# A change to a kernel

A Trainium2 kernel in raw Bass. Each change is traced through the code before it is run; then its result is given, and at the end why.

## The inputs

From the reference program:

~~~python
kernel_name = 'mk_cond_resid_d4_seqx_r4_5d671f'
~~~

The reference program's inputs, by name, type and shape:

~~~text
x: float32 [128, 64, 1024]
cond_128: float32 [128, 128]
fside_S_0: float32 [64]
L0_cond_weight: float32 [64, 16, 9]
L0_cond_c_weight: float32 [64, 128]
L1_cond_W0: float32 [128, 128]
L1_cond_b0: float32 [128]
L1_cond_W1: float32 [128, 128]
L1_cond_b1: float32 [128]
L1_cond_W2: float32 [128, 8]
L1_cond_b2: float32 [8]
L1_cond_weight: float32 [8, 64, 64, 1]
L1_cond_bias_k: float32 [8, 64]
L2_cond_W0: float32 [128, 128]
L2_cond_b0: float32 [128]
L2_cond_W1: float32 [128, 128]
L2_cond_b1: float32 [128]
L2_cond_W2: float32 [128, 8]
L2_cond_b2: float32 [8]
L2_cond_weight: float32 [8, 64, 64, 1]
L2_cond_bias_k: float32 [8, 64]
L3_cond_W0: float32 [128, 128]
L3_cond_b0: float32 [128]
L3_cond_W1: float32 [128, 128]
L3_cond_b1: float32 [128]
L3_cond_W2: float32 [128, 8]
L3_cond_b2: float32 [8]
L3_cond_weight: float32 [8, 64, 64, 1]
L3_cond_bias_k: float32 [8, 64]
~~~

## The kernel

This version passes the check below. Lines that stand in the diff are not repeated here, as marked.

~~~python
from contextlib import ExitStack
import numpy as np
import concourse.bass as bass
from concourse import mybir
F32 = mybir.dt.float32
F32R = mybir.dt.float32r
ALU = mybir.AluOpType
ACT = mybir.ActivationFunctionType
AX_X = mybir.AxisListType.X
B, C, L = 128, 64, 1024
G, CG = 4, 16
TAPS, PAD = 9, 4
# ... lines 13 to 18 stand in the diff
D = 128
K = 8
KR = K + 1
PARTS = 4
NL = 3
N = S * J
NH = C // 2
# ... lines 26 to 45 stand in the diff
        def sem(name):
            return ctx.enter_context(nc.semaphore(name))
# ... lines 48 to 70 stand in the diff
        recip = sb("recip", [B, NL])
        att = sb("att", [B, NL, K])
        att_pad = sb("att_pad", [B, NL, 128], F32R)
        att_parts = att_pad[:, :, 0:PARTS * KR].rearrange("b n (t k) -> b n t k", t=PARTS)
        att_t = sb("att_t", [128, NL, B], F32R)
        vrow = sb("vrow", [B, C])
# ... lines 77 to 89 stand in the diff
        a21_dup = sb("a21_dup", [128, 2, PR, G, 2, CG])
# ... lines 91 to 98 stand in the diff
        x_in = [sem("x_in0"), sem("x_in1")]
        stored = [sem("stored0"), sem("stored1")]
        ones_set, toep_set, zeros_set = sem("ones_set"), sem("toep_set"), sem("zeros_set")
        hid1_ps, hid1_set, hid2_ps, hid2_set = sem("hid1_ps"), sem("hid1_set"), sem("hid2_ps"), sem("hid2_set")
        c0_ps, c0_set = sem("c0_ps"), sem("c0_set")
        logit_ps, centred, exp_set, att_set = sem("logit_ps"), sem("centred"), sem("exp_set"), sem("att_set")
        softmax_chain, bias_chain = sem("softmax_chain"), sem("bias_chain")
# ... lines 106 to 126 stand in the diff
        block = ctx.enter_context(nc.Block())
        @block.sync
        def _(sp):
            def load(q, par):
                sp.dma_start(x_sb[:, par].rearrange("p g s j -> p (g s j)"),
                             x_h[bass.ds(q * 128, 128), :]).then_inc(x_in[par], 16)
            def store(q, par):
                sp.wait_ge(out_act, 2 * q + 2)
# ... lines 135 to 167 stand in the diff
            pool.wait_ge(parts_zero, 1)
            nc.gpsimd.memset(att_parts[:, :, 0::2, K:KR].bitcast(F32), 1.0).then_inc(parts_zero, 1)
# ... lines 170 to 219 stand in the diff
                              start=True, stop=True)
# ... lines 221 to 226 stand in the diff
                              a21_dup[:, par, pr].rearrange("p g r i -> p (g r i)"), a3_diag[:, par, pr, :],
                              start=True, stop=True)
# ... lines 229 to 236 stand in the diff
                v_hi, v_lo = y_hi[:, par, :, s, :], y_lo[:, par, :, s, :]
                o = mix_ps[s % 2][:, :].rearrange("p (h j) -> p h j", h=QP)
                mm(o, m_hi, v_hi, start=True, stop=False)
                mm(o, m_lo, v_hi, start=False, stop=False)
                mm(o, m_hi, v_lo, start=False, stop=True).then_inc(mix_done, 1)
            pe.wait_ge(net_in, 32)
            pe.wait_ge(ones_set, 2)
            for n in range(NL):
                last = mm(bank[4][:, B * n:B * n + B], w0[:, n, :], cond, start=True, stop=True)
            last.then_inc(hid1_ps, 1)
# ... lines 247 to 266 stand in the diff
                    pe.wait_ge(c0_set, 2)
                else:
                    pe.wait_ge(vcol_set, n)
                mm(bank[5][:, :], vcol[:], mixrow[:, n, :], start=True, stop=True).then_inc(prod_ps, 1)
            def bias_turn(n):
                pe.wait_ge(vrow_set, n + 1)
# ... lines 273 to 282 stand in the diff
            for t in range(NTAB):
                n, c = divmod(t, TG)
                if t >= len(t_bank):
                    pe.wait_ge(tab_act, t - len(t_bank) + 1)
                    pe.wait_ge(tab_dve, dve_banks(t - len(t_bank) + 1))
                for i in range(NG):
# ... lines 289 to 298 stand in the diff
                    bias_products(1)
                if t == BIAS_TURNS[1]:
                    bias_turn(1)
                if t == BIAS_PRODUCTS[1]:
                    bias_products(2)
# ... lines 304 to 309 stand in the diff
            mix(0, 0, 0)
            pe.wait_ge(vcol_set, NL)
            mix(0, 0, 1)
# ... lines 313 to 337 stand in the diff
                for pr in range(PR):
                    src = pair_ps[:, C * pr:C * pr + C].rearrange("p (g o i) -> p g o i", g=G, o=1)
                    nc.scalar.activation(a21_dup[:, par, pr], src.to_broadcast([128, G, 2, CG]),
                                         ACT.Copy).then_inc(a21_set, 1)
            def mix_high(q, par):
                act.wait_ge(mixf_set, 2 * q + 2)
                nc.scalar.activation(mix_hi[:, par].rearrange("p s n -> p (s n)"),
                                     mix_f[:].rearrange("p a r o -> p (a r o)"), ACT.Copy).then_inc(mixhi_set, 1)
            def finish(q, it, par, s):
                act.wait_ge(mix_done, 4 * q + s + 1)
                if s == 0:
                    wait(act, stored[par], 16 * it)
                nc.scalar.activation(out_sb[:, par, s, :], mix_ps[s % 2][:, :], ACT.Identity,
                                     bias=beta[:, bass.ds(S * q + s, 1)]).then_inc(out_act, 1)
            act.wait_ge(hid1_ps, 1)
# ... lines 353 to 373 stand in the diff
                for half in range(1 if shared(t) else 2):
                    src = t_bank[t % 3][C * half:C * half + C, :].rearrange("m (i p h) -> m p i h", i=NG, h=2)
                    at = NH * half + NG * c
                    for h in range(2):
                        last = nc.scalar.activation(table[n][C * h:C * h + C, :, at:at + NG],
                                                    src[:, :, :, h], ACT.Copy)
                last.then_inc(tab_act, 1)
# ... lines 381 to 426 stand in the diff
                for r in range(2):
                    nc.vector.tensor_scalar(mix_f[:, :, r, :], src, parity[:, r:r + 1], None,
                                            ALU.mult).then_inc(mixf_set, 1)
            def mix_low(q, par):
                dve.wait_ge(mixhi_set, q + 1)
                nc.vector.tensor_tensor(mix_lo[:, par].rearrange("p s n -> p (s n)"),
                                        mix_f[:].rearrange("p a r o -> p (a r o)"),
                                        mix_hi[:, par].rearrange("p s n -> p (s n)").bitcast(F32),
                                        ALU.subtract).then_inc(mixlo_set, 1)
            def finish(q, it, par, s):
                dve.wait_ge(mix_done, 4 * q + s + 1)
                if s == 1:
                    wait(dve, stored[par], 16 * it)
                nc.vector.tensor_scalar(out_sb[:, par, s, :], mix_ps[s % 2][:, :],
                                        beta[:, bass.ds(S * q + s, 1)], None, ALU.add).then_inc(out_dve, 1)
            def bias_sum(n):
                dve.wait_ge(prod_ps, n + 1)
                if n == 0:
                    dve.wait_ge(att_set, 1)
                for k in range(K):
                    if n + k:
                        dve.wait_ge(bias_chain, n * K + k)
                    ins = nc.vector.scalar_tensor_tensor(
                        out=vrow[:], in0=bank[5][:, C * k:C * k + C], scalar=att[:, n, k:k + 1], in1=vrow[:],
                        op0=ALU.mult, op1=ALU.add).then_inc(bias_chain, 1)
                dve.wait_ge(bias_chain, n * K + K)
                if n < NL - 1:
                    nc.vector.tensor_copy(top[:, 0:1], vrow[:, 0:1]).then_inc(vrow_set, 1)
# ... lines 455 to 474 stand in the diff
            dve.wait_ge(softmax_chain, 1)
            nc.vector.tensor_tensor(expo[:], logits, top[:].unsqueeze(2).to_broadcast([B, NL, K]),
                                    ALU.subtract).then_inc(centred, 1)
            dve.wait_ge(exp_set, 1)
            nc.vector.tensor_reduce(total[:], expo[:], AX_X, ALU.add).then_inc(softmax_chain, 1)
            dve.wait_ge(softmax_chain, 2)
            nc.vector.reciprocal(recip[:], total[:]).then_inc(softmax_chain, 1)
            dve.wait_ge(softmax_chain, 3)
            nc.vector.tensor_tensor(att[:], expo[:], recip[:].unsqueeze(2).to_broadcast([B, NL, K]),
                                    ALU.mult).then_inc(att_set, 1)
            dve.wait_ge(parts_zero, 2)
            dve.wait_ge(att_set, 1)
            twice = att[:].unsqueeze(2).to_broadcast([B, NL, 2, K])
            high = att_parts[:, :, 0::2, 0:K]
            nc.vector.tensor_copy(high, twice).then_inc(parts_set, 1)
# ... lines 490 to 499 stand in the diff
                src = t_bank[t % 3][C:2 * C, :].rearrange("m (i p h) -> m p i h", i=NG, h=2)
                at = NH + NG * c
                for h in range(2):
                    last = nc.vector.tensor_copy(table[n][C * h:C * h + C, :, at:at + NG], src[:, :, :, h])
                last.then_inc(tab_dve, 1)
            t_bank = [bank[4], bank[6], bank[7]]
# ... lines 506 to 561 stand in the diff
    eye = np.eye(C, dtype=f)
    def table_rows(w, m_is_out):
        w = np.concatenate([w, eye[None]])
        w = w if m_is_out else w.transpose(0, 2, 1)
        return w.reshape(KR, C, 2, NH).transpose(0, 3, 2, 1)
    def pack(parts, widths):
        parts = [np.asarray(parts[n]).reshape(-1, w) for n, w in widths.items()]
        rows = max(len(p) for p in parts)
        return np.concatenate([np.pad(p, ((0, rows - len(p)), (0, 0))) for p in parts], 1)
    ws = [a[p + "weight"].reshape(K, C, C) for p in mixes]
    net = {
        "cond": a["cond_128"].T,
        "w0": np.stack([a[p + "W0"] for p in mixes], 1),
        "w1": np.stack([a[p + "W1"] for p in mixes], 1),
        "w2": np.stack([a[p + "W2"] for p in mixes], 1),
# ... lines 577 to 589 stand in the diff
                                  biask[None]]),
        "mats": np.stack([table_rows(w, n == 0) for n, w in enumerate(ws)], 1).reshape(KR * CH, CW),
    }
    nc = bacc.Bacc("TRN2", target_bir_lowering=False, num_devices=1)
    sent, args = {}, []
    for name, v in arrays.items():
        v = np.ascontiguousarray(v)
        sent[f"in_{name}"] = v
        args.append(nc.dram_tensor(f"in_{name}", v.shape, mybir.dt.from_np(v.dtype), kind="ExternalInput").ap())
    args.append(nc.dram_tensor("out", (NQ * 128, S * QP * J), F32, kind="ExternalOutput").ap())
    cond_resid_kernel(nc, *args)
    got = run_bass_kernel_spmd(nc, [sent], core_ids=[0]).results[0]["out"]
    return got.reshape(NQ, G, 2, CG, S, QP, J).transpose(0, 4, 1, 3, 6, 5, 2).reshape(B, C, L)
~~~

## The check

Each version is built for the chip and then run in the instruction-level simulator with its race detector on. The run must end, and the outputs must be finite and agree with the reference within bounds. A version can fail by a data race, a semaphore race, a deadlock, NaN or inf, wrong values, a read of memory that it has not written, or a refusal by the build. The simulator fills memory that was never written with NaN and refuses most reads of bytes that still belong to an earlier tile.

## Change 1, to the kernel above

~~~diff
--- before.py
+++ after.py
@@ -13,6 +13,7 @@
 PH = 8
 J = L // PH
 QP = PH // 2
+JX = J + 1
 S = 4
 NQ = B // S
 PR = S // 2
@@ -26,20 +27,22 @@
 NG = 4
 TG = NH // NG
 NTAB = NL * TG
-BIAS_TURNS = (6, 14)
-BIAS_PRODUCTS = (8, 16)
+BIAS_TURNS = (5, 13)
+BIAS_PRODUCTS = (7, 15)
+CONV_AFTER = {3: (1, 0), 6: (1, 1), 9: (1, 2), 12: (1, 3), 16: (2, 0), 20: (2, 1)}
 CH = 12
 CW = NL * NH * 2 * C // CH
-NET = dict(cond=B, w0=NL * D, b01=2 * NL, cw=C, fcol=1, w1=NL * D, w2=NL * K, ident=128, parity=2)
+NET = dict(cond=B, w0=NL * D, b01=2 * NL, cw=C, fcol=1, w1=NL * D, w2=NL * K)
+KEPT = dict(ident=128, parity=2)
 ROW = dict(frow=C, b2=NL * K)
-TOEP = dict(toep=2 * G * QP * 32, eye_tap=QP * 32)
+TOEP = dict(toep=2 * G * 128, eye_tap=2 * 128)
 def columns(tile, widths):
     out, at = {}, 0
     for name, n in widths.items():
         out[name] = tile[:, at:at + n]
         at += n
     return out
-def cond_resid_kernel(nc, x_h, net_h, row_h, toep_h, mixrow_h, mats_h, out_h):
+def cond_resid_kernel(nc, x_h, net_h, kept_h, row_h, toep_h, mixrow_h, mats_h, out_h):
     with ExitStack() as ctx:
         def sb(name, shape, dt=F32):
             return ctx.enter_context(nc.sbuf_tensor(name, shape, dt))
@@ -48,23 +51,23 @@
         bank = [ctx.enter_context(nc.psum_tensor(f"bank{i}", [128, 512], F32)) for i in range(8)]
         conv_ps, mix_ps = bank[0:4], bank[4:6]
         pair_ps, comp_ps = bank[6], bank[7]
-        net = sb("net", [128, sum(NET.values())])
+        table = [sb(f"table{n}", [128, B // 2, C]) for n in range(NL)]
+        early = columns(table[2][:].rearrange("p b c -> p (b c)"), dict(net=sum(NET.values()), mixrow=NL * K * C))
+        net = early["net"]
+        mixrow = early["mixrow"][0:C + 1].rearrange("p (n m) -> p n m", n=NL)
+        kept = sb("kept", [128, sum(KEPT.values())])
         row = sb("row", [1, sum(ROW.values())])
-        toep_all = sb("toep_all", [128, sum(TOEP.values())])
         part = columns(net, NET)
-        cond, cw, ident, parity = part["cond"], part["cw"], part["ident"], part["parity"]
+        cond, cw = part["cond"], part["cw"]
+        ident, parity = columns(kept, KEPT).values()
         w0, w1, w2 = (part[n].rearrange("p (n m) -> p n m", n=NL) for n in ("w0", "w1", "w2"))
         b01 = part["b01"].rearrange("p (t n) -> p t n", t=2)
         fcol = part["fcol"][0:C, :]
         frow, b2 = columns(row, ROW).values()
-        toep, eye_tap = columns(toep_all, TOEP).values()
-        toep = toep.rearrange("p (d g h m) -> p d g h m", d=2, g=G, h=QP)
-        mixrow = sb("mixrow", [C + 1, NL, K * C])
-        mats_hi = sb("mats_hi", [KR * CH, CW], F32R)
+        toep_hi = sb("toep_hi", [128, 2, G, 128], F32R)
+        toep_lo = sb("toep_lo", [128, 2, G, 128], F32R)
         mixtab = sb("mixtab", [128, NL, NH, 2 * C], F32R)
         ones = sb("ones", [1, B])
-        hid1 = sb("hid1", [D, NL, B])
-        hid2 = sb("hid2", [D, NL, B])
         top = sb("top", [B, NL])
         expo = sb("expo", [B, NL, K])
         total = sb("total", [B, NL])
@@ -77,13 +80,20 @@
         vcol = sb("vcol", [C + 1, B])
         vdup = sb("vdup", [B, G, 2, CG])
         beta = sb("beta", [128, B])
-        table = [sb(f"table{n}", [128, B // 2, C]) for n in range(NL)]
-        x_sb = sb("x_sb", [128, 2, G, S, J])
+        x_sb = sb("x_sb", [128, 2, G, S, JX])
+        x_hi = sb("x_hi", [128, 2, G, S, JX], F32R)
+        x_lo = sb("x_lo", [128, 2, G, S, JX], F32R)
+        conv_sb = sb("conv_sb", [128, 2, G, N])
+        out_sb = sb("out_sb", [128, 2, S, QP * J])
+        y_sb, y_hi, y_lo = (mixtab[:, n].rearrange("p (r h s) j -> p r h s j", r=2, h=QP) for n in range(NL))
+        y_sb = y_sb.bitcast(F32)
         mats = x_sb[:, 1].rearrange("p g s j -> p (g s j)")[0:KR * CH, 0:CW]
-        y_hi = sb("y_hi", [128, 2, QP, S, J], F32R)
-        y_lo = sb("y_lo", [128, 2, QP, S, J], F32R)
-        out_sb = sb("out_sb", [128, 2, S, QP * J])
+        mats_hi = conv_sb[:, 1].rearrange("p g n -> p (g n)")[0:KR * CH, 0:CW].bitcast(F32R)
         mats_lo = out_sb[:, 0].rearrange("p s n -> p (s n)")[0:KR * CH, 0:CW].bitcast(F32R)
+        second = columns(out_sb[:, 1].rearrange("p s n -> p (s n)"), dict(TOEP, hid1=NL * B, hid2=NL * B))
+        toep, eye_tap = second["toep"], second["eye_tap"]
+        toep_all = out_sb[:, 1].rearrange("p s n -> p (s n)")[:, 0:sum(TOEP.values())]
+        hid1, hid2 = (second[n].rearrange("p (n b) -> p n b", n=NL) for n in ("hid1", "hid2"))
         a1_pair = sb("a1_pair", [128, 2, PR, C])
         a2_diag = sb("a2_diag", [128, 2, PR, 2 * C])
         a3_diag = sb("a3_diag", [128, 2, PR, 2 * C])
@@ -91,8 +101,8 @@
         mix_f = sb("mix_f", [128, S * G, 2, CG])
         mix_hi = sb("mix_hi", [128, 2, S, 128], F32R)
         mix_lo = sb("mix_lo", [128, 2, S, 128], F32R)
-        net_in, toep_in, mats_in, mixrow_in, tab_in = (
-            sem(n) for n in ("net_in", "toep_in", "mats_in", "mixrow_in", "tab_in"))
+        net_in, kept_in, toep_in, mats_in, mixrow_in, tab_in = (
+            sem(n) for n in ("net_in", "kept_in", "toep_in", "mats_in", "mixrow_in", "tab_in"))
         mats_hi_set, mats_lo_set, parts_zero, parts_set = (
             sem(n) for n in ("mats_hi_set", "mats_lo_set", "parts_zero", "parts_set"))
         mixtab_zero = sem("mixtab_zero")
@@ -106,21 +116,18 @@
         att_t_ps, att_t_set = sem("att_t_ps"), sem("att_t_set")
         prod_ps, vrow_set, vcol_ps, vcol_set = sem("prod_ps"), sem("vrow_set"), sem("vcol_ps"), sem("vcol_set")
         tab_ps, tab_act, tab_dve = sem("tab_ps"), sem("tab_act"), sem("tab_dve")
-        conv_done, hi_done, lo_done = sem("conv_done"), sem("hi_done"), sem("lo_done")
+        toep_hi_set, toep_lo_set = sem("toep_hi_set"), sem("toep_lo_set")
+        xhi_set, xlo_set, conv_done, conv_out = (sem(n) for n in ("xhi_set", "xlo_set", "conv_done", "conv_out"))
+        moved = [sem("moved0"), sem("moved1")]
+        yhi_set, ylo_set, a3_in = sem("yhi_set"), sem("ylo_set"), sem("a3_in")
         pair_in, a21_ps, a21_set, comp_done = sem("pair_in"), sem("a21_ps"), sem("a21_set"), sem("comp_done")
         mixf_set, mixhi_set, mixlo_set = sem("mixf_set"), sem("mixhi_set"), sem("mixlo_set")
         mix_done, out_act, out_dve = sem("mix_done"), sem("out_act"), sem("out_dve")
         def shared(t):
-            return t % 3 != 2
+            return t % 4 != 3
         def dve_banks(t):
             return sum(shared(u) for u in range(t))
         PEEL = 4
-        def steps(eng, step, first=0, last=NQ):
-            for q in range(first, PEEL):
-                step(q, q // 2, q % 2)
-            with eng.Fori(PEEL // 2, last // 2) as it:
-                for par in range(2):
-                    step(2 * it + par, it, par)
         def wait(eng, s, value):
             if not isinstance(value, int) or value > 0:
                 eng.wait_ge(s, value)
@@ -135,33 +142,57 @@
                 sp.wait_ge(out_dve, 2 * q + 2)
                 sp.dma_start(out_h[bass.ds(q * 128, 128), :],
                              out_sb[:, par].rearrange("p s n -> p (s n)")).then_inc(stored[par], 16)
-            sp.dma_start(net[:], net_h).then_inc(net_in, 16)
+            def move(q, par, g):
+                if g == 0:
+                    wait(sp, ylo_set, q - 1)
+                sp.wait_ge(conv_out, 4 * q + g + 1)
+                sp.dma_start(y_sb[32 * g:32 * g + 32, par].rearrange("p h s j -> p h (s j)"),
+                             conv_sb[:, par, g, :]).then_inc(moved[par], 16)
+            sp.dma_start(net, net_h).then_inc(net_in, 16)
+            sp.dma_start(kept[:], kept_h).then_inc(kept_in, 16)
             sp.dma_start(row[:], row_h).then_inc(net_in, 16)
-            sp.dma_start(toep_all[:], toep_h).then_inc(toep_in, 16)
+            sp.dma_start(toep_all, toep_h).then_inc(toep_in, 16)
+            sp.dma_start(mats, mats_h).then_inc(mats_in, 16)
             load(0, 0)
-            sp.dma_start(mats, mats_h).then_inc(mats_in, 16)
-            sp.dma_start(mixrow[:], mixrow_h).then_inc(mixrow_in, 16)
+            sp.dma_start(mixrow, mixrow_h).then_inc(mixrow_in, 16)
             sp.wait_ge(mixtab_zero, 2)
-            sp.wait_ge(zeros_set, 4)
-            for i, (src, ready) in enumerate(((mats_hi[:], mats_hi_set), (mats_lo, mats_lo_set))):
+            for i, (src, ready) in enumerate(((mats_hi, mats_hi_set), (mats_lo, mats_lo_set))):
                 sp.wait_ge(ready, 1)
                 for j in range(2):
                     rows = slice(KR * (2 * i + j), KR * (2 * i + j + 1))
                     dst = mixtab[rows].rearrange("k n c m -> k (n c m)").rearrange("k (c n) -> k c n", c=CH)
                     sp.dma_start(dst.bitcast(F32), src.bitcast(F32)).then_inc(tab_in, 16)
             load(1, 1)
-            def step(q, it, par):
-                sp.wait_ge(conv_done, 4 * q + 4)
-                load(q + 2, par)
-                if not isinstance(q, int) or q > 0:
-                    store(q - 1, 1 - par)
-            steps(sp, step, 0, NQ - 2)
+            sp.wait_ge(xhi_set, 1)
+            sp.wait_ge(xlo_set, 1)
+            load(2, 0)
+            sp.wait_ge(tab_ps, TG)
+            for g in range(G):
+                move(0, 0, g)
+            def step(q, par):
+                if not isinstance(q, int) or q + 2 < NQ:
+                    sp.wait_ge(xhi_set, q + 1)
+                    sp.wait_ge(xlo_set, q + 1)
+                    load(q + 2, par)
+                move(q, par, 0)
+                if not isinstance(q, int) or q >= 3:
+                    store(q - 3, 1 - par)
+                for g in range(1, G):
+                    move(q, par, g)
+            for q in range(1, PEEL):
+                step(q, q % 2)
+            with sp.Fori(PEEL // 2, NQ // 2 - 1) as it:
+                step(2 * it, 0)
+                step(2 * it + 1, 1)
+            step(NQ - 2, 0)
+            step(NQ - 1, 1)
             for q in range(NQ - 3, NQ):
                 store(q, q % 2)
             for par in range(2):
                 sp.wait_ge(stored[par], 16 * (NQ // 2))
         @block.gpsimd
         def _(pool):
+            nc.gpsimd.memset(mixtab[:, 1:].bitcast(F32), 0.0).then_inc(mixtab_zero, 1)
             nc.gpsimd.memset(ones[:], 1.0).then_inc(ones_set, 1)
             nc.gpsimd.memset(vcol[:], 1.0).then_inc(ones_set, 1)
             nc.gpsimd.memset(att_pad[:].bitcast(F32), 0.0).then_inc(parts_zero, 1)
@@ -170,50 +201,59 @@
             nc.gpsimd.memset(a2_diag[:], 0.0).then_inc(zeros_set, 1)
             nc.gpsimd.memset(a3_diag[:], 0.0).then_inc(zeros_set, 1)
             pool.wait_ge(zeros_set, 2)
-            nc.gpsimd.memset(mixtab[C // 2:C, 1:].bitcast(F32), 0.0).then_inc(zeros_set, 1)
-            pool.wait_ge(zeros_set, 3)
-            nc.gpsimd.memset(mixtab[C:, 1:].bitcast(F32), 0.0).then_inc(zeros_set, 1)
-            pool.wait_ge(zeros_set, 4)
-            pool.wait_ge(tab_act, NTAB)
-            pool.wait_ge(tab_dve, dve_banks(NTAB))
-            def step(q, it, par):
+            def lower_mats(q, par):
                 wait(pool, a21_ps, q - 1)
+                wait(pool, a3_in, 2 * q if not isinstance(q, int) or q > 1 else 0)
+                here = bass.ds(PR * q, PR)
+                wait(pool, pair_in, 3 * q)
+                nc.gpsimd.tensor_copy(a1_pair[:, par], table[0][:, here, :]).then_inc(pair_in, 1)
+                for h in range(2):
+                    rows = slice(C * h, C * h + C)
+                    pool.wait_ge(pair_in, 3 * q + h + 1)
+                    nc.gpsimd.tensor_copy(a2_diag[rows, par, :, C * h:C * h + C],
+                                          table[1][rows, here, :]).then_inc(pair_in, 1)
+            def upper_mats(q, par):
                 wait(pool, comp_done, q - 1)
+                pool.wait_ge(pair_in, 3 * q + 3)
                 here = bass.ds(PR * q, PR)
-                wait(pool, pair_in, 5 * q)
-                n = 0
-                nc.gpsimd.tensor_copy(a1_pair[:, par], table[0][:, here, :]).then_inc(pair_in, 1)
-                for t, diag in ((table[1], a2_diag), (table[2], a3_diag)):
-                    for h in range(2):
-                        rows = slice(C * h, C * h + C)
-                        pool.wait_ge(pair_in, 5 * q + n + 1)
-                        n += 1
-                        nc.gpsimd.tensor_copy(diag[rows, par, :, C * h:C * h + C],
-                                              t[rows, here, :]).then_inc(pair_in, 1)
-            steps(pool, step)
+                for h in range(2):
+                    rows = slice(C * h, C * h + C)
+                    wait(pool, a3_in, 2 * q + h)
+                    nc.gpsimd.tensor_copy(a3_diag[rows, par, :, C * h:C * h + C],
+                                          table[2][rows, here, :]).then_inc(a3_in, 1)
+            def tables_full(t):
+                pool.wait_ge(tab_act, t)
+                pool.wait_ge(tab_dve, dve_banks(t))
+            tables_full(2 * TG)
+            lower_mats(0, 0)
+            lower_mats(1, 1)
+            pool.wait_ge(pair_in, 6)
+            tables_full(NTAB)
+            upper_mats(0, 0)
+            upper_mats(1, 1)
+            def step(q, par):
+                lower_mats(q, par)
+                upper_mats(q, par)
+            for q in range(2, PEEL):
+                step(q, q % 2)
+            with pool.Fori(PEEL // 2, NQ // 2) as it:
+                step(2 * it, 0)
+                step(2 * it + 1, 1)
         @block.tensor
         def _(pe):
             mm = nc.tensor.matmul
-            def conv_own(q, it, par, qp):
-                if qp == 0:
-                    pe.wait_ge(x_in[par], 16 * it + 16)
-                wait(pe, hi_done, 4 * q + qp - 3)
-                wait(pe, lo_done, 4 * q + qp - 3)
-                for g in range(G):
-                    mm(conv_ps[qp][32 * g:32 * g + 32, :], toep[:, 0, g, qp, :],
-                       x_sb[:, par, g].rearrange("p s j -> p (s j)"), start=True, stop=False)
-            def conv_next(par, qp):
-                o = conv_ps[qp][:, :].rearrange("p (s j) -> p s j", s=S)
-                src, dst = (slice(0, J - 1), slice(1, J)) if qp < QP // 2 else (slice(1, J), slice(0, J - 1))
-                for g in range(G):
-                    last = mm(o[32 * g:32 * g + 32, :, dst], toep[:, 1, g, qp, :], x_sb[:, par, g, :, src],
-                              start=False, stop=True)
+            def conv(q, par, g):
+                if g == 0:
+                    pe.wait_ge(xhi_set, q + 1)
+                    pe.wait_ge(xlo_set, q + 1)
+                wait(pe, conv_out, 4 * q + g - 3)
+                o = conv_ps[g][:, :].rearrange("p (s j) -> p s j", s=S)
+                for i, (w, v) in enumerate(((toep_hi, x_hi), (toep_lo, x_hi), (toep_hi, x_lo))):
+                    for d in range(2):
+                        last = mm(o, w[:, d, g, :], v[:, par, g, :, d:d + J], start=i + d == 0, stop=i + d == 3)
                 last.then_inc(conv_done, 1)
-            def conv(q, it, par, qp):
-                conv_own(q, it, par, qp)
-                conv_next(par, qp)
             def compose_lower(q, par):
-                pe.wait_ge(pair_in, 5 * q + 5)
+                pe.wait_ge(pair_in, 3 * q + 3)
                 wait(pe, a21_set, 2 * q)
                 for pr in range(PR):
                     last = mm(pair_ps[:, C * pr:C * pr + C], a2_diag[:, par, pr, :], a1_pair[:, par, pr, :],
@@ -221,6 +261,7 @@
                 last.then_inc(a21_ps, 1)
             def compose_upper(q, par):
                 pe.wait_ge(a21_set, 2 * q + 2)
+                pe.wait_ge(a3_in, 2 * q + 2)
                 wait(pe, mixf_set, 2 * q)
                 for pr in range(PR):
                     last = mm(comp_ps[:, 128 * pr:128 * pr + 128],
@@ -229,8 +270,8 @@
                 last.then_inc(comp_done, 1)
             def mix(q, par, s):
                 if s == 0:
-                    pe.wait_ge(hi_done, 4 * q + 4)
-                    pe.wait_ge(lo_done, 4 * q + 4)
+                    pe.wait_ge(yhi_set, q + 1)
+                    pe.wait_ge(ylo_set, q + 1)
                     pe.wait_ge(mixlo_set, q + 1)
                 wait(pe, out_dve if s % 2 else out_act, 2 * q + s // 2)
                 m_hi, m_lo = mix_hi[:, par, s, :], mix_lo[:, par, s, :]
@@ -247,20 +288,20 @@
             mm(bank[5][:, 0:C], cond, cw, start=True, stop=False)
             mm(bank[5][:, 0:C], ones[:], frow, start=False, stop=True).then_inc(c0_ps, 1)
             mm(bank[6][0:C, 0:B], cw, cond, start=True, stop=True).then_inc(c0_ps, 1)
-            pe.wait_ge(toep_set, 1)
-            conv(0, 0, 0, 0)
             pe.wait_ge(hid1_set, NL)
             for n in range(NL):
                 last = mm(bank[7][:, B * n:B * n + B], w1[:, n, :], hid1[:, n, :], start=True, stop=True)
             last.then_inc(hid2_ps, 1)
-            conv(0, 0, 0, 1)
             pe.wait_ge(hid2_set, NL)
             for n in range(NL):
                 o = bank[4][:, K * n:K * n + K]
                 mm(o, hid2[:, n, :], w2[:, n, :], start=True, stop=False)
                 last = mm(o, ones[:], b2[:, K * n:K * n + K], start=False, stop=True)
             last.then_inc(logit_ps, 1)
-            conv(0, 0, 0, 2)
+            pe.wait_ge(toep_hi_set, 1)
+            pe.wait_ge(toep_lo_set, 1)
+            conv(0, 0, 0)
+            conv(0, 0, 1)
             def bias_products(n):
                 if n == 0:
                     pe.wait_ge(mixrow_in, 16)
@@ -273,10 +314,12 @@
                 nc.tensor.transpose(bank[5][0:C, 0:B], vrow[:], ident).then_inc(vcol_ps, 1)
             bias_products(0)
             pe.wait_ge(parts_set, 2)
+            pe.wait_ge(kept_in, 16)
             for n in range(NL):
                 last = nc.tensor.transpose(bank[7][:, B * n:B * n + B], att_pad[:, n, :].bitcast(F32), ident)
             last.then_inc(att_t_ps, 1)
-            conv(0, 0, 0, 3)
+            conv(0, 0, 2)
+            conv(0, 0, 3)
             pe.wait_ge(att_t_set, 1)
             pe.wait_ge(tab_in, 16 * PARTS)
             t_bank = [bank[4], bank[6], bank[7]]
@@ -289,10 +332,9 @@
                     last = mm(t_bank[t % 3][:, B * i:B * i + B], mixtab[:, n, NG * c + i, :], att_t[:, n, :],
                               start=True, stop=True)
                 last.then_inc(tab_ps, 1)
-                if t % 6 == 2:
-                    conv_own(1, 0, 1, t // 6)
-                if t % 6 == 5:
-                    conv_next(1, t // 6)
+                if t in CONV_AFTER:
+                    q, g = CONV_AFTER[t]
+                    conv(q, q % 2, g)
                 if t == BIAS_TURNS[0]:
                     bias_turn(0)
                 if t == BIAS_PRODUCTS[0]:
@@ -304,6 +346,10 @@
             pe.wait_ge(vrow_set, NL)
             nc.tensor.transpose(bank[5][:, 0:B], vdup[:].rearrange("b g r o -> b (g r o)"),
                                 ident).then_inc(vcol_ps, 1)
+            conv(2, 0, 2)
+            conv(2, 0, 3)
+            pe.wait_ge(tab_act, NTAB)
+            pe.wait_ge(tab_dve, dve_banks(NTAB))
             compose_lower(0, 0)
             compose_upper(0, 0)
             compose_lower(1, 1)
@@ -313,25 +359,38 @@
             compose_upper(1, 1)
             mix(0, 0, 2)
             mix(0, 0, 3)
-            def step(q, it, par):
-                for qp in range(QP):
-                    conv(q, it, par, qp)
-                    if qp == 0:
-                        compose_lower(q, par)
-                    if qp == 2:
-                        compose_upper(q, par)
-                    mix(q - 1, 1 - par, qp)
-            steps(pe, step, 2)
+            def step(q, par):
+                for g in range(G):
+                    conv(q, par, g)
+                    if g == 0:
+                        compose_lower(q - 1, 1 - par)
+                    if g == 2:
+                        compose_upper(q - 1, 1 - par)
+                    mix(q - 2, par, g)
+            step(3, 1)
+            with pe.Fori(PEEL // 2, NQ // 2) as it:
+                step(2 * it, 0)
+                step(2 * it + 1, 1)
+            compose_lower(NQ - 1, 1)
+            for s in range(S // 2):
+                mix(NQ - 2, 0, s)
+            compose_upper(NQ - 1, 1)
+            for s in range(S // 2, S):
+                mix(NQ - 2, 0, s)
             for s in range(S):
                 mix(NQ - 1, 1, s)
         @block.scalar
         def _(act):
-            def y_high(q, par, qp):
-                act.wait_ge(conv_done, 4 * q + qp + 1)
-                if qp == 0:
-                    wait(act, mix_done, 4 * q - 4)
-                nc.scalar.activation(y_hi[:, par, qp], conv_ps[qp][:, :].rearrange("p (s j) -> p s j", s=S),
-                                     ACT.Copy).then_inc(hi_done, 1)
+            def x_high(q, it, par):
+                act.wait_ge(x_in[par], 16 * it + 16)
+                wait(act, conv_done, 4 * q - 4)
+                nc.scalar.activation(x_hi[:, par].rearrange("p g s j -> p (g s j)"),
+                                     x_sb[:, par].rearrange("p g s j -> p (g s j)"), ACT.Copy).then_inc(xhi_set, 1)
+            def conv_copy(q, it, par, g):
+                act.wait_ge(conv_done, 4 * q + g + 1)
+                if g == 0:
+                    wait(act, moved[par], 16 * G * it)
+                nc.scalar.activation(conv_sb[:, par, g, :], conv_ps[g][:, :], ACT.Copy).then_inc(conv_out, 1)
             def a21_copy(q, par):
                 act.wait_ge(a21_ps, q + 1)
                 wait(act, comp_done, q - 1)
@@ -353,21 +412,26 @@
             for n in range(NL):
                 nc.scalar.activation(hid1[:, n, :], bank[4][:, B * n:B * n + B], ACT.Gelu,
                                      bias=b01[:, 0, n:n + 1]).then_inc(hid1_set, 1)
+            act.wait_ge(toep_set, 1)
+            nc.scalar.activation(toep_hi[:].rearrange("p d g m -> p (d g m)"), toep,
+                                 ACT.Copy).then_inc(toep_hi_set, 1)
             act.wait_ge(hid2_ps, 1)
             for n in range(NL):
                 nc.scalar.activation(hid2[:, n, :], bank[7][:, B * n:B * n + B], ACT.Gelu,
                                      bias=b01[:, 1, n:n + 1]).then_inc(hid2_set, 1)
-            y_high(0, 0, 0)
             act.wait_ge(mats_in, 16)
-            nc.scalar.activation(mats_hi[:], mats, ACT.Copy).then_inc(mats_hi_set, 1)
+            nc.scalar.activation(mats_hi, mats, ACT.Copy).then_inc(mats_hi_set, 1)
+            x_high(0, 0, 0)
             act.wait_ge(centred, 1)
             nc.scalar.activation(expo[:], expo[:], ACT.Exp).then_inc(exp_set, 1)
-            y_high(0, 0, 1)
-            y_high(0, 0, 2)
+            conv_copy(0, 0, 0, 0)
+            conv_copy(0, 0, 0, 1)
             act.wait_ge(att_t_ps, 1)
             nc.scalar.activation(att_t[:], bank[7][:, 0:NL * B].rearrange("k (n b) -> k n b", n=NL),
                                  ACT.Copy).then_inc(att_t_set, 1)
-            y_high(0, 0, 3)
+            conv_copy(0, 0, 0, 2)
+            conv_copy(0, 0, 0, 3)
+            x_high(1, 0, 1)
             def table_bank(t):
                 n, c = divmod(t, TG)
                 act.wait_ge(tab_ps, t + 1)
@@ -381,46 +445,65 @@
             t_bank = [bank[4], bank[6], bank[7]]
             for t in range(NTAB):
                 table_bank(t)
-                if t % 6 == 0 and t:
-                    y_high(1, 1, t // 6 - 1)
+                if t - 1 in CONV_AFTER:
+                    q, g = CONV_AFTER[t - 1]
+                    conv_copy(q, q // 2, q % 2, g)
+                if t == TG:
+                    x_high(2, 1, 0)
                 if t - 1 in BIAS_TURNS:
                     act.wait_ge(vcol_ps, BIAS_TURNS.index(t - 1) + 1)
                     nc.scalar.activation(vcol[0:C, :], bank[5][0:C, 0:B], ACT.Copy).then_inc(vcol_set, 1)
-            y_high(1, 1, 3)
             a21_copy(0, 0)
+            conv_copy(2, 1, 0, 2)
+            conv_copy(2, 1, 0, 3)
             act.wait_ge(vcol_ps, NL)
             nc.scalar.activation(beta[:], bank[5][:, 0:B], ACT.Copy).then_inc(vcol_set, 1)
+            x_high(3, 1, 1)
             mix_high(0, 0)
             a21_copy(1, 1)
             act.wait_ge(vcol_set, NL)
             finish(0, 0, 0, 0)
             mix_high(1, 1)
             finish(0, 0, 0, 2)
-            def step(q, it, par, itm):
-                y_high(q, par, 0)
-                a21_copy(q, par)
-                finish(q - 1, itm, 1 - par, 0)
-                y_high(q, par, 1)
-                y_high(q, par, 2)
-                mix_high(q, par)
-                finish(q - 1, itm, 1 - par, 2)
-                y_high(q, par, 3)
-            for q in range(2, PEEL):
-                step(q, q // 2, q % 2, (q - 1) // 2)
-            with act.Fori(PEEL // 2, NQ // 2) as it:
-                step(2 * it, it, 0, it - 1)
-                step(2 * it + 1, it, 1, it)
+            def step(q, it, par, it_next):
+                conv_copy(q, it, par, 0)
+                if not isinstance(q, int) or q + 1 < NQ:
+                    x_high(q + 1, it_next, 1 - par)
+                a21_copy(q - 1, 1 - par)
+                finish(q - 2, it - 1, par, 0)
+                conv_copy(q, it, par, 1)
+                conv_copy(q, it, par, 2)
+                mix_high(q - 1, 1 - par)
+                finish(q - 2, it - 1, par, 2)
+                conv_copy(q, it, par, 3)
+            step(3, 1, 1, 2)
+            with act.Fori(PEEL // 2, NQ // 2 - 1) as it:
+                step(2 * it, it, 0, it)
+                step(2 * it + 1, it, 1, it + 1)
+            step(NQ - 2, NQ // 2 - 1, 0, NQ // 2 - 1)
+            step(NQ - 1, NQ // 2 - 1, 1, NQ // 2)
+            a21_copy(NQ - 1, 1)
+            finish(NQ - 2, NQ // 2 - 1, 0, 0)
+            mix_high(NQ - 1, 1)
+            finish(NQ - 2, NQ // 2 - 1, 0, 2)
             finish(NQ - 1, NQ // 2 - 1, 1, 0)
             finish(NQ - 1, NQ // 2 - 1, 1, 2)
         @block.vector
         def _(dve):
-            def y_low(q, par, qp):
-                dve.wait_ge(hi_done, 4 * q + qp + 1)
-                if qp == 0:
-                    wait(dve, mix_done, 4 * q - 4)
-                nc.vector.tensor_tensor(y_lo[:, par, qp].rearrange("p s j -> p (s j)"), conv_ps[qp][:, :],
-                                        y_hi[:, par, qp].rearrange("p s j -> p (s j)").bitcast(F32),
-                                        ALU.subtract).then_inc(lo_done, 1)
+            def x_low(q, par):
+                dve.wait_ge(xhi_set, q + 1)
+                wait(dve, conv_done, 4 * q - 4)
+                nc.vector.tensor_tensor(x_lo[:, par].rearrange("p g s j -> p (g s j)"),
+                                        x_sb[:, par].rearrange("p g s j -> p (g s j)"),
+                                        x_hi[:, par].rearrange("p g s j -> p (g s j)").bitcast(F32),
+                                        ALU.subtract).then_inc(xlo_set, 1)
+            def y_split(q, it, par):
+                dve.wait_ge(moved[par], 16 * G * it + 16 * G)
+                wait(dve, mix_done, 4 * q - 4)
+                v, hi, lo = (t[:, par].rearrange("p h s j -> p (h s j)") for t in (y_sb, y_hi, y_lo))
+                nc.vector.tensor_copy(hi, v).then_inc(yhi_set, 1)
+                dve.wait_ge(yhi_set, q + 1)
+                nc.vector.tensor_tensor(lo, v, hi.bitcast(F32), ALU.subtract).then_inc(ylo_set, 1)
             def mix_full(q):
                 dve.wait_ge(comp_done, q + 1)
                 src = comp_ps[:, 0:S * C].rearrange("p (a o) -> p a o", o=CG)
@@ -455,20 +538,23 @@
                 else:
                     src = vrow[:].rearrange("b (g o i) -> b g o i", g=G, o=1)
                     nc.vector.tensor_copy(vdup[:], src.to_broadcast([B, G, 2, CG])).then_inc(vrow_set, 1)
-            nc.vector.memset(mixtab[C // 2:C, 0].bitcast(F32), 0.0).then_inc(mixtab_zero, 1)
-            nc.vector.memset(mixtab[C:, 0].bitcast(F32), 0.0).then_inc(mixtab_zero, 1)
+            nc.vector.memset(mixtab[:, 0].bitcast(F32), 0.0).then_inc(mixtab_zero, 1)
             dve.wait_ge(toep_in, 16)
-            own = toep[:, 0].rearrange("p g h m -> p g (h m)")
-            nc.vector.tensor_tensor(own, own, eye_tap.unsqueeze(1).to_broadcast([128, G, QP * 32]),
-                                    ALU.add).then_inc(toep_set, 1)
+            taps = toep.rearrange("p (d g m) -> p d g m", d=2, g=G)
+            eyes = eye_tap.rearrange("p (d o m) -> p d o m", d=2, o=1)
+            nc.vector.tensor_tensor(taps, taps, eyes.to_broadcast([128, 2, G, 128]), ALU.add).then_inc(toep_set, 1)
             dve.wait_ge(c0_ps, 2)
             nc.vector.tensor_copy(vrow[:], bank[5][:, 0:C]).then_inc(c0_set, 1)
             dve.wait_ge(ones_set, 2)
             nc.vector.tensor_scalar(vcol[0:C, :], bank[6][0:C, 0:B], fcol, None, ALU.add).then_inc(c0_set, 1)
-            y_low(0, 0, 0)
+            dve.wait_ge(toep_hi_set, 1)
+            nc.vector.tensor_tensor(toep_lo[:].rearrange("p d g m -> p (d g m)"), toep,
+                                    toep_hi[:].rearrange("p d g m -> p (d g m)").bitcast(F32),
+                                    ALU.subtract).then_inc(toep_lo_set, 1)
             dve.wait_ge(mats_hi_set, 1)
-            nc.vector.tensor_tensor(mats_lo, mats, mats_hi[:].bitcast(F32),
+            nc.vector.tensor_tensor(mats_lo, mats, mats_hi.bitcast(F32),
                                     ALU.subtract).then_inc(mats_lo_set, 1)
+            x_low(0, 0)
             logits = bank[4][:, 0:NL * K].rearrange("b (n k) -> b n k", n=NL)
             dve.wait_ge(logit_ps, 1)
             nc.vector.tensor_reduce(top[:], logits, AX_X, ALU.max).then_inc(softmax_chain, 1)
@@ -490,10 +576,8 @@
             dve.wait_ge(parts_set, 1)
             nc.vector.tensor_tensor(att_parts[:, :, 1::2, 0:K], twice, high.bitcast(F32),
                                     ALU.subtract).then_inc(parts_set, 1)
-            y_low(0, 0, 1)
-            y_low(0, 0, 2)
             bias_sum(0)
-            y_low(0, 0, 3)
+            x_low(1, 1)
             def table_bank(t):
                 n, c = divmod(t, TG)
                 dve.wait_ge(tab_ps, t + 1)
@@ -506,56 +590,64 @@
             for t in range(NTAB):
                 if shared(t):
                     table_bank(t)
-                if t % 6 == 0 and t:
-                    y_low(1, 1, t // 6 - 1)
+                if t == TG + 1:
+                    x_low(2, 0)
                 if t - 1 in BIAS_PRODUCTS:
                     bias_sum(BIAS_PRODUCTS.index(t - 1) + 1)
-            y_low(1, 1, 3)
+            y_split(0, 0, 0)
+            x_low(3, 1)
             mix_full(0)
             mix_low(0, 0)
             dve.wait_ge(vcol_set, NL)
             finish(0, 0, 0, 1)
+            y_split(1, 0, 1)
             mix_full(1)
             mix_low(1, 1)
             finish(0, 0, 0, 3)
-            def step(q, it, par, itm):
-                y_low(q, par, 0)
-                y_low(q, par, 1)
-                finish(q - 1, itm, 1 - par, 1)
-                mix_full(q)
-                y_low(q, par, 2)
-                mix_low(q, par)
-                y_low(q, par, 3)
-                finish(q - 1, itm, 1 - par, 3)
-            for q in range(2, PEEL):
-                step(q, q // 2, q % 2, (q - 1) // 2)
-            with dve.Fori(PEEL // 2, NQ // 2) as it:
+            def step(q, it, par, it_prev):
+                if not isinstance(q, int) or q + 1 < NQ:
+                    x_low(q + 1, 1 - par)
+                finish(q - 2, it - 1, par, 1)
+                y_split(q - 1, it_prev, 1 - par)
+                mix_full(q - 1)
+                mix_low(q - 1, 1 - par)
+                finish(q - 2, it - 1, par, 3)
+            step(3, 1, 1, 1)
+            with dve.Fori(PEEL // 2, NQ // 2 - 1) as it:
                 step(2 * it, it, 0, it - 1)
                 step(2 * it + 1, it, 1, it)
+            step(NQ - 2, NQ // 2 - 1, 0, NQ // 2 - 2)
+            step(NQ - 1, NQ // 2 - 1, 1, NQ // 2 - 1)
+            y_split(NQ - 1, NQ // 2 - 1, 1)
+            mix_full(NQ - 1)
+            mix_low(NQ - 1, 1)
+            finish(NQ - 2, NQ // 2 - 1, 0, 1)
+            finish(NQ - 2, NQ // 2 - 1, 0, 3)
             finish(NQ - 1, NQ // 2 - 1, 1, 1)
             finish(NQ - 1, NQ // 2 - 1, 1, 3)
 def toeplitz(weight):
     w = weight.reshape(G, CG, CG, TAPS)
-    out = np.zeros((CG, PH, 2, G, QP, 2, CG), weight.dtype)
+    out = np.zeros((CG, PH, 2, G, 2, CG, QP), weight.dtype)
     for p in range(PH):
         for n in range(PH):
-            for side in range(2):
-                shift = 0 if side == 0 else (-PH if n < PH // 2 else PH)
-                tap = p + shift - n + PAD
+            for d in range(2):
+                tap = p + PH * d - n
                 if 0 <= tap < TAPS:
-                    out[:, p, side, :, n // 2, n % 2, :] = w[:, :, :, tap].transpose(2, 0, 1)
-    return out.reshape(128, 2, G, QP, 2 * CG)
+                    out[:, p, d, :, n % 2, :, n // 2] = w[:, :, :, tap].transpose(2, 0, 1)
+    return out.reshape(128, 2, G, 128)
 def kernel(**inputs):
     import concourse.bacc as bacc
     from concourse.bass_utils import run_bass_kernel_spmd
     a = {k: np.asarray(v) for k, v in inputs.items()}
     f = np.float32
     mixes = [f"L{n}_cond_" for n in (1, 2, 3)]
-    x = a["x"].reshape(NQ, S, G, CG, J, PH).transpose(0, 3, 5, 2, 1, 4).reshape(NQ * 128, G * N)
-    eye_tap = np.zeros((CG, PH, QP, 2, CG), f)
+    x = np.pad(a["x"], ((0, 0), (0, 0), (PAD, PH - PAD)))
+    x = x.reshape(NQ, S, G, CG, JX, PH).transpose(0, 3, 5, 2, 1, 4).reshape(NQ * 128, G * S * JX)
+    eye_tap = np.zeros((CG, PH, 2, 2, CG, QP), f)
     for c in range(CG):
-        for p in range(PH):
-            eye_tap[c, p, p // 2, p % 2, c] = 1
+        for n in range(PH):
+            d, p = divmod(n + PAD, PH)
+            eye_tap[c, p, d, n % 2, c, n // 2] = 1
     parity = np.zeros((G, 2, CG, 2), f)
     parity[:, 0, :, 0] = 1
     parity[:, 1, :, 1] = 1
@@ -577,13 +669,12 @@
         "b01": np.stack([np.stack([a[p + b] for p in mixes], 1) for b in ("b0", "b1")], 1),
         "cw": a["L0_cond_c_weight"].T,
         "fcol": a["fside_S_0"],
-        "ident": np.eye(128, dtype=f),
-        "parity": parity,
     }
     biask = np.stack([a[p + "bias_k"].reshape(K * C) for p in mixes])
     arrays = {
         "x": x,
         "net": pack(net, NET),
+        "kept": pack({"ident": np.eye(128, dtype=f), "parity": parity}, KEPT),
         "row": pack({"frow": a["fside_S_0"], "b2": np.concatenate([a[p + "b2"] for p in mixes])}, ROW),
         "toep": pack({"toep": toeplitz(a["L0_cond_weight"]), "eye_tap": eye_tap}, TOEP),
         "mixrow": np.concatenate([np.stack([w.transpose(2, 0, 1).reshape(C, K * C) for w in ws], 1),
~~~

### Trace

1. Hunks in order, no judgement.
- Constants: JX=129, BIAS_TURNS (5,13), BIAS_PRODUCTS (7,15), CONV_AFTER; `net` split into `net` and `kept`; TOEP=1024+256.
- Buffers: net/mixrow inside `table[2]`; toep, eye_tap, hid1, hid2 inside `out_sb[:,1]`; mats_hi inside `conv_sb[:,1]`; y_sb/y_hi/y_lo are `mixtab[:,0..2]`; new x_hi, x_lo, conv_sb, toep_hi, toep_lo.
- Semaphores: kept_in, toep_hi_set, toep_lo_set, xhi_set, xlo_set, conv_out, moved, yhi_set, ylo_set, a3_in. `shared` becomes t%4!=3.
- SP: `move` DMAs, later stores. Pool: lower and upper copies. PE: F32R conv into bank g, mix two steps behind. ACT: x_high, conv_copy. DVE: x_low, y_split. Host: padded x, new toeplitz and eye_tap.

2. Space, in bytes per partition. Tables 49152, mixtab 49152, x_sb/x_hi/x_lo 3×16512=49536, conv_sb and out_sb 32768, toep_hi/lo 8192: 188800. kept 520, row 352, ones 512, att_pad and att_t 3072, vrow 256, vcol/vdup/beta 1536: 195048. a1 1024, a2/a3/a21 6144, mix_f 2048, mix_hi/lo 8192: 212456. top, expo, total, recip, att 228: 212684. The Trainium skill (SBUF) gives 224−16 ≈ 208 KiB = 212992. At most about 300 bytes stay. Rounding sizes up to 32 adds about 84. It fits, narrowly; builder constants are unseen.

3. Overlay sizes. net=128+384+6+64+1+384+24=991, plus mixrow 1536 = 2527 ≤ 4096. second=1280+384+384=2048, exactly `S*QP*J`. mats 1024 ≤ 2064. Every overlay is in range.

4. Convolution arithmetic. Padded input 8j+n+tap = 8(j+d)+p gives tap=p+8d−n, as coded. The eye uses n+PAD=8d+p. Output column m=64r+4i+h. `move` sends 128 rows to 32 rows × 4: row 4(16r+i)+h lands at partition 32g+16r+i, slot h, which is the order `mix` reads. Host indexing gives (in, G, out), matching transpose(2,0,1). The six matmuls have start only at i=d=0 and stop only at i=2,d=1. Each covers one 512-column bank. Values agree; the dropped lo×lo term is tiny.

5. Is the source shape of `move`, [128,512] against [32,4,512], safe? The mats DMA has the same kind of pairing, 108 rows into [9,12,1024]. No SBUF-side pattern as written steps partitions in a later dimension, which is the case the Trainium skill's DMA page warns of. Partition starts are 0,32,64,96.

6. Who still reads `table[2]` contents when it is overwritten? First overwrite is t=16, after `tab_ps`≥17. bias_products(2) runs at t=15 before it on PE, and matmuls complete in program order. b01 reads reach PE by hid1_set/hid2_set, fcol by c0_set≥2. mixrow DMA is awaited at products 0. Ordered.

7. mixtab as y. move(0) waits `tab_ps`≥8, so all reads of n=0 are over. y_split(0) comes after DVE saw tab_ps≥23 (t=23 is unshared). y_hi par 0 is n=1, finished. y_lo par 0 is n=2 rows 0–15, read by t=16..19; t=23 reads rows 28–31, disjoint. y_split(1) follows mix_full(0), whose comp_done≥1 comes after t=23 on PE. The suspected overlap with t=23 does not occur.

8. The other aliases. mats_hi: conv_copy(1,0) needs conv(1,0), which PE issues after tab_in≥64. mats: load(1,1) waits mats_hi_set and mats_lo_set. mats_lo: finish(0) comes after tables. toep/hid: finish(1) is long after PE consumed toep_lo_set and hid2. The zero fill: Pool fills n=1,2, DVE n=0, one increment each, and SP waits `mixtab_zero`≥2.
- kept: PE waits kept_in before ident; DVE's parity read follows comp_done from PE.

9. Table phase. conv(1,0) at t=3 wants xlo_set≥2: DVE x_low(1,1) precedes its table loop, ACT x_high(1) precedes its own, and load(1,1) needs `mixtab_zero` and the mats splits. bias_turn(0) at t=5 wants vrow_set 1; products(1) at t=7 want vcol_set 1, given by ACT at t=6; bias_sum(1) is at DVE t=8; turn(1) at 13, ACT t=14, products(2) at 15. x_high(2) at ACT t=8 and x_low(2) at DVE t=9 precede conv(2,0) at t=16. conv(2,2) and (2,3) want conv_out 7 and 8, given at ACT t=10 and 13. No cycle.
- dve_banks(16)=12 and dve_banks(24)=18 match the shared counts.

10. First bodies. PE: lower(0) wants pair_in 3, upper(0) a3_in 2, mix(0,0) yhi, ylo, mixlo 1. ACT: a21(0), conv_copy(2,2), (2,3), beta, x_high(3) with x_in[1]≥32; SP step 1 issued load(3,1) on xhi/xlo≥2. DVE: y_split(0) moved[0]≥64, then x_low(3). ACT reaches x_high(3) without needing DVE's mix work, so this closes.
- Pool: lower(1) waits pair_in 3 and skips a3_in; upper(0) takes a3_in 0,1; lower(2) waits a3_in 4 and pair_in 6. Cross-core completions are waited.

11. Middle trip q=10, par 0. conv(10,0): xhi/xlo 11, conv_out≥37 (copy of 9,0). x_high(11): conv_done≥40, x_hi par 1 free of conv(9). conv_copy(10,0): moved[0]≥320=5 rounds. move(10,0): ylo_set≥9, y_split(8). y_split(9,it 4): moved[1]≥320, mix_done≥32, so mix(7) is over. mix_high(9) follows comp_done≥10, issued after mix(7). store(7,1) waits out 16; finish(8) waits stored[0]≥64, stores 0,2,4,6. Nothing early.
- moved[par] for q+2 increments only after ylo_set q+1, hence after DVE passed its wait; ACT's wait precedes conv_out for q. x_in likewise is behind xhi_set. No shared count is ambiguous.

12. Last trips. SP loop q=4..29 loads to 31; steps 30, 31 store 27, 28; the tail stores 29..31; stored=256 each. PE tail: lower(31), mix(30,0..1), upper(31), mix(30,2..3), mix(31). DVE tail waits comp_done 32 before finish(30,1); PE reaches upper(31) needing out_dve only 60, available. mix_low(31) wants mixhi 32, which ACT issues after finish(30,0). mix(30,3) then gets out_dve 61. It ends.

13. Operands. y_split copies F32 to F32R on DVE, as parts do. DVE pairs start at partition 0. conv moving slices have odd row pitch 129 and start d=1: 4-byte aligned, which the Trainium skill (SBUF, operand start alignment) permits; it does not say more for float32r. Mix and table banks 4–7 are reused after tab_act/tab_dve and vcol_set; conv banks are read only by ACT before conv_out.

14. Weighing. No fault was found. The riskiest new access is y_split over mixtab, closed by DVE's `tab_ps` waits and `dve.wait_ge(comp_done, q + 1)`. Residual doubts are the narrow space margin and a float32r build rule on odd pitch. The forecast is that it should pass.

Verdict before the run: it passes the check (chance of passing: 77 in 100).

### Result

The version passed the check.

## Why change 1 passed

A near version failed with a data race:

~~~text
PsumBankConflict: PSUM bank conflict (core 0): DVE READ(bank6) and the earlier PE WRITE(bank6) both use PSUM bank 6, partitions 64-95, and nothing orders them: the earlier instruction is PE instruction #193 and engine DVE is only synchronized with PE instructions through #175.
Prior Instruction I-688 :  PE Matmult wait:S[pair_in]>=3 out=[dt.float32@bank6_set:[[512, 128], [1, 64]]] in=[dt.float32@a1_pair_set:[[256, 128], [1, 64]], dt.float32@a2_diag_set:[[512, 128], [1, 128]]] start_tensor_calc=True stop_tensor_calc=True tile_size=(128, 128) tile_position=(0, 0) 
[cut]
~~~

From that version to this one:

~~~diff
--- before.py
+++ after.py
@@ -349,4 +349,6 @@
             conv(2, 0, 2)
             conv(2, 0, 3)
+            pe.wait_ge(tab_act, NTAB)
+            pe.wait_ge(tab_dve, dve_banks(NTAB))
             compose_lower(0, 0)
             compose_upper(0, 0)
~~~

The place where this change could most easily break is PSUM bank 6 at the hand-over from tables to pair products. `compose_lower(0, 0)` writes `pair_ps = bank[6]`, and `t_bank` gives bank 6 to t=22, whose upper half DVE still copies because `shared(22)` holds.

Before the change, Pool waited for `tab_act` at `NTAB` and for all of `tab_dve` before any copy, so `pair_in` implied that the banks were drained. Now `lower_mats(0, 0)` starts after `tables_full(2 * TG)`. `pair_in` at 3 proves only the first 16 tables, not t=22. PE therefore needs its own `pe.wait_ge(tab_act, NTAB)` and `pe.wait_ge(tab_dve, dve_banks(NTAB))`, 24 and 18.

The near version lacks exactly those two lines. Its message names a PE matmul waiting on `S[pair_in]>=3`, with output in bank6, against a DVE read of bank6, partitions 64-95, with nothing ordering them. The DVE read is likely the table copy of t=22, since its instruction is not printed.

`compose_upper(0, 0)` is also held by `a3_in`, which Pool raises only after `tables_full(NTAB)`. The rule is in the message and in the Trainium skill's PSUM page: two engines must be kept apart per bank and quadrant.

On a chip. No chip run of this version is shown, and a pass in the simulator leaves that open.

The trace in hindsight. The forecast was right. Step 13 decided the bank question, in one clause: "Mix and table banks 4–7 are reused after tab_act/tab_dve and vcol_set". That is true, but it does not say that `pair_in` no longer covers the tables. Step 10 gives "lower(0) wants pair_in 3" without asking what that count proves, and step 14 ranks `y_split` over `mixtab` as the riskiest access instead. Recounted: 212684 bytes against about 212,800 leaves only about 100; `dve_banks(24)` is 18; conv(10,0) needs `conv_out` 37. The pass settles, for this build and simulator, the space doubt and the odd 129-element pitch with float32r. The padding guess in step 2 rested on unseen builder constants.

To carry over. When a producer's wait is moved earlier or split, as Pool's wait for all tables was here, list every consumer that relied on it indirectly, and check per PSUM bank that each new writer still waits for the last reader on every engine.
